# A change to a kernel

A Trainium2 kernel in raw Bass. Each change is traced through the code before it is run; then its result is given, and at the end why.

## The inputs

From the reference program:

~~~python
kernel_name = 'mk_decoder_preln_d4_seqx_r8_d52a82'
~~~

The reference program's inputs, by name, type and shape:

~~~text
x: float32 [8, 256, 128]
ctx_1024: float32 [8, 256, 128]
_lenS2: int32 [8]
L0_attn_W_q1: float32 [128, 128]
L0_attn_b_q1: float32 [128]
L0_attn_W_q2: float32 [128, 128]
L0_attn_b_q2: float32 [128]
L0_attn_W_k1: float32 [128, 128]
L0_attn_b_k1: float32 [128]
L0_attn_W_k2: float32 [128, 128]
L0_attn_b_k2: float32 [128]
L0_attn_W_v: float32 [128, 128]
L0_attn_b_v: float32 [128]
L0_attn_W_out: float32 [128, 128]
L0_attn_b_out: float32 [128]
L0_attn_ln_g: float32 [128]
L0_attn_ln_b: float32 [128]
L0_xattn_Wq: float32 [128, 128]
L0_xattn_bq: float32 [128]
L0_xattn_Wk: float32 [128, 128]
L0_xattn_bk: float32 [128]
L0_xattn_Wv: float32 [128, 128]
L0_xattn_bv: float32 [128]
L0_xattn_Wf: float32 [128, 128]
L0_xattn_bf: float32 [128]
L0_ffn_weight: float32 [128, 128]
L1_attn_attn_norm_w: float32 [128]
L1_attn_Wqkv_w: float32 [384, 128]
L1_attn_Wqkv_b: float32 [384]
L1_attn_attn_out_w: float32 [128, 128]
L1_attn_attn_out_b: float32 [128]
L1_attn_normf_w: float32 [128]
L1_attn_m_in_w: float32 [4, 772, 128]
L1_attn_m_conv_w: float32 [4, 512, 4]
L1_attn_m_conv_b: float32 [4, 512]
L1_attn_m_dt_bias: float32 [4, 4]
L1_attn_m_A_log: float32 [4, 4]
L1_attn_m_D: float32 [4, 4]
L1_attn_m_norm_w: float32 [4, 256]
L1_attn_m_out_w: float32 [4, 128, 256]
L1_attn_fc1_w: float32 [512, 128]
L1_attn_fc2_w: float32 [128, 256]
L1_attn_final_norm_w: float32 [128]
L1_xattn_w_proj: float32 [128, 128]
L1_xattn_b_proj: float32 [128]
L1_ffn_wf: float32 [128, 128]
L1_ffn_uf: float32 [128, 128]
L1_ffn_bf: float32 [128]
L1_ffn_wi: float32 [128, 128]
L1_ffn_ui: float32 [128, 128]
L1_ffn_bi: float32 [128]
L1_ffn_wc: float32 [128, 128]
L1_ffn_uc: float32 [128, 128]
L1_ffn_bc: float32 [128]
L1_ffn_wo: float32 [128, 128]
L1_ffn_uo: float32 [128, 128]
L1_ffn_bo: float32 [128]
L1_ffn_in_c: float32 [128]
L2_attn_time_decay: float32 [128]
L2_attn_time_first: float32 [128]
L2_attn_Wk_t: float32 [128, 128]
L2_attn_Wv_t: float32 [128, 128]
L2_attn_Wr_t: float32 [128, 128]
L2_attn_Wk_c: float32 [512, 128]
L2_attn_Wv_c: float32 [128, 512]
L2_attn_Wr_c: float32 [128, 128]
L2_attn_ln1_g: float32 [128]
L2_attn_ln1_b: float32 [128]
L2_attn_ln2_g: float32 [128]
L2_attn_ln2_b: float32 [128]
L2_attn_mix_k: float32 [128]
L2_attn_mix_v: float32 [128]
L2_attn_mix_r: float32 [128]
L2_attn_cmix_k: float32 [128]
L2_attn_cmix_r: float32 [128]
L2_xattn_Wq: float32 [128, 1024]
L2_xattn_Wk: float32 [128, 1024]
L2_xattn_Wv: float32 [128, 1024]
L2_xattn_Wo: float32 [1024, 128]
L2_xattn_q_norm_w: float32 [64]
L2_xattn_k_norm_w: float32 [64]
L2_ffn_Wg: float32 [128, 8]
L2_ffn_W1: float32 [8, 128, 256]
L2_ffn_b1: float32 [8, 256]
L2_ffn_W2: float32 [8, 256, 128]
L2_ffn_b2: float32 [8, 128]
L3_attn_Wqkvg: float32 [512, 128]
L3_attn_bqkvg: float32 [512]
L3_attn_wave_frequency: float32 [16]
L3_attn_wave_damping: float32 [16]
L3_attn_wave_phase: float32 [16]
L3_attn_field_coupling: float32 [16, 16]
L3_attn_Wout: float32 [128, 128]
L3_attn_bout: float32 [128]
L3_xattn_Wq: float32 [128, 128]
L3_xattn_bq: float32 [128]
L3_xattn_Wk: float32 [128, 128]
L3_xattn_bk: float32 [128]
L3_xattn_Wv: float32 [128, 128]
L3_xattn_bv: float32 [128]
L3_xattn_Wo: float32 [128, 128]
L3_xattn_bo: float32 [128]
L3_ffn_Wr: float32 [128, 8]
L3_ffn_W1: float32 [8, 128, 512]
L3_ffn_b1: float32 [8, 512]
L3_ffn_W2: float32 [8, 512, 128]
L3_ffn_b2: float32 [8, 128]
L3_ffn_fw1: float32 [128, 512]
L3_ffn_fb1: float32 [512]
L3_ffn_fw2: float32 [512, 128]
L3_ffn_fb2: float32 [128]
~~~

## The kernel

This version passes the check below. Parts that the changes do not touch are left out, as marked.

~~~python
import numpy as np
import concourse.bass as bass
import concourse.mybir as mybir
from concourse.alu_op_type import AluOpType as ALU
from contextlib import ExitStack
F32 = mybir.dt.float32
BF16 = mybir.dt.bfloat16
I32 = mybir.dt.int32
ACT = mybir.ActivationFunctionType
AXX = mybir.AxisListType.X
B, S, D = 8, 256, 128
P = 128
HALVES = S // P
NT = B * HALVES
T = B * S
H = 16
HD = D // H
HW = 64
# ... lines 19 to 21 left out
BANK = 512
QUARTERS = T // BANK
M_LAYERS, D_INNER, D_STATE, H_SSM, D_CONV = 4, 256, 128, 4, 4
HP = D_INNER // H_SSM
# ... lines 26 to 28 left out
E8 = 8
MOE2_H = 256
MOE3_H = 512
CAP = max(int(1.25 * (1024 * 2 / E8)), 4)
# ... lines 33 to 67 left out
    return sum(c for _, c in pack)
# ... lines 69 to 73 left out
    def up(self, *what):
        self.count += self.step
        key = (self.k.stage, *what)
        assert self.k.counting or self.table[key] == self.count, key
        assert not self.k.counting or key not in self.table, key
        self.table[key] = self.count
        if self.engine:
            self.k.latest[self.engine] = self.sem, self.count
        return self.sem, self.step
    def at(self, *what):
        return self.of(self.k.stage, *what)
# ... lines 85 to 89 left out
class Signals:
    def __init__(self, k):
        of = lambda engine: lambda name: Signal(k, name, 1, engine)
        sig = of("tensor")
        self.scored, self.compared, self.turned, self.summed = sig("scored"), sig("compared"), sig("turned"), sig("summed")
        self.projected, self.spread, self.multiplied, self.rolled = sig("projected"), sig("spread"), sig("multiplied"), sig("rolled")
        sig = of("vector")
        self.stats, self.moments, self.variance, self.rstd = sig("stats"), sig("moments"), sig("variance"), sig("rstd")
        self.normed, self.flat_v, self.maxed, self.added = sig("normed"), sig("flat_v"), sig("maxed"), sig("added")
        self.cut, self.divided, self.flip_v, self.vector = sig("cut"), sig("divided"), sig("flip_v"), sig("vector")
        self.biased, self.formed = sig("biased"), sig("formed")
        sig = of("scalar")
        self.deviation, self.flat_s, self.weighed, self.flip_s = sig("deviation"), sig("flat_s"), sig("weighed"), sig("flip_s")
        self.stacked, self.lowered, self.scalar, self.gated = sig("stacked"), sig("lowered"), sig("scalar"), sig("gated")
        self.scaled = sig("scaled")
        sig = of("gpsimd")
        self.pool, self.preset, self.placed = sig("pool"), sig("preset"), sig("placed")
        sig = lambda name, step: Signal(k, name, step)
        self.loaded = {n: sig(f"loaded_{n}", 16) for n in
# ... lines 109 to 114 stand in the diff
        return self.loaded[name].sem, 16
class Null:
    def made(self, *args, **kw):
# ... lines 118 to 124 stand in the diff
    return k.ctx.enter_context(k.nc.sbuf_tensor(name, shape, dt))
def carve(k, name, cols, dt):
    words = cols if dt == F32 else (cols + 1) // 2
    buf, at, size = k.arenas[name]
    assert at + words <= size, (name, at, words, size)
    k.arenas[name] = (buf, at + words, size)
    ap = buf[:, at:at + words]
    return ap if dt == F32 else ap.bitcast(dt)
def tmp(k, cols, dt=F32):
    return carve(k, "scratch", cols, dt)
def tmp2(k, cols, dt=F32):
    return carve(k, "early", cols, dt)
def tmp3(k, cols, dt=F32):
    return carve(k, "l2", cols, dt)
def allocate(k, nc, ctx, dram):
    k.nc, k.ctx, k.dram, k.signals, k.stage, k.counting, k.latest = nc, ctx, dram, [], -1, True, {}
    sizes = {r: sum(columns(c) for _, c, where in PACKS if where == r) for r in ("keep", "early", "late")}
    keep = sb(k, "w_keep", [P, sizes["keep"]])
    early = sb(k, "w_early", [P, max(sizes["early"], sizes["late"])])
    k.w, k.pack_dst = {}, {}
    at = {"keep": 0, "early": 0, "late": 0}
# ... lines 146 to 152 left out
        at[region] = o
    k.w["upto2"] = keep[:, P:3 * P]
    k.X, k.XN = sb(k, "X", [P, NT, D]), sb(k, "XN", [P, NT, D])
    k.XNT, k.CT, k.CX = sb(k, "XNT", [P, T]), sb(k, "CT", [P, T]), sb(k, "CX", [P, NT, D])
# ... lines 157 to 166 left out
    k.bank = [ctx.enter_context(nc.psum_tensor(f"bank{i}", [P, BANK], F32)) for i in range(8)]
# ... lines 168 to 170 left out
def join(k, e):
    for last in k.ended:
        e.wait_ge(*last)
# ... lines 174 to 179 left out
def variance_dve(k, dve, tag):
    s, (m0, m1, v0, v1) = k.s, (k.stats[:, :, n] for n in (1, 4, 2, 5))
    spread, total, var = k.moments[:, 0, :], k.moments[:, 1, :], k.moments[:, 2, :]
    dve.tensor_tensor(spread, m0, m1, ALU.subtract).then_inc(*s.moments.up(tag, "spread"))
# ... lines 184 to 211 left out
def shift_dve(k, dve, tag):
    total = k.moments[:, 1, :]
# ... lines 214 to 218 left out
def all_normed(k, e, tag):
    e.wait_ge(*normed(k, tag, NT - 3))
    e.wait_ge(*normed(k, tag, NT - 1))
# ... lines 222 to 268 left out
def turned_act(k, act, tag, dst, quarters=(1, 3)):
    s = k.s
    for q in quarters:
        act.wait_ge(*s.turned.at(tag, q))
        act.activation(dst(q), k.bank[q][:, :], ACT.Copy).then_inc(*s.flat_s.up(tag, q))
# ... lines 274 to 278 left out
def quarter(buf, q):
    return buf[:, q * BANK:(q + 1) * BANK]
# ... lines 281 to 299 left out
def product_pe(k, pe, tag, lhs, weight, made, pieces=1):
# ... lines 301 to 326 left out
def mm(pe, out, lhsT, rhs, start=True, stop=True):
    return pe.matmul(out, lhsT, rhs, start=start, stop=stop, skip_group_check=True)
class OnePass:
# ... lines 330 to 333 left out
        self.turned = [tmp(k, BANK) for _ in range(lag[1] + 1)]
# ... lines 335 to 344 left out
        s, bank = self.k.s, self.k.bank[g % 3]
# ... lines 346 to 353 left out
        s, bank, ex = self.k.s, self.k.bank[3], self.expo[g % len(self.expo)]
# ... lines 355 to 380 left out
    def exponential_act(self, act, g):
# ... lines 382 to 385 left out
        for t in range(HALVES):
            a = act.activation(self.expo[g % n][:, t * S:(t + 1) * S], self.k.bank[g % 3][:, t * S:(t + 1) * S], ACT.Exp,
                               bias=self.neg[g % len(self.neg)][:, t:t + 1])
# ... lines 389 to 415 left out
        self.expo, self.turned, self.accs = many(4, tmp, BANK), many(6, tmp, BANK), many(8, tmp3, S)
        self.vals = many(2, tmp3, HALVES * H * self.WIDTH)
        self.neg, self.inverse = many(4, tmp, HALVES), many(2, tmp, H)
        self.place = {}
# ... lines 420 to 486 left out
        bank, n = self.bank(piece), self.number[piece]
# ... lines 488 to 552 left out
        bank, bias = self.bank(piece), k.w["a_bias_bc"]
# ... lines 554 to 609 left out
    def lower_act(self, act, q):
        s = self.k.s
        act.wait_ge(*s.summed.at("v", q))
        if q >= 8:
            act.wait_ge(*s.projected.at("G1", q // 4 - 2))
        act.activation(self.accs[q % 8], self.k.bank[5][:, q % 2 * S:(q % 2 + 1) * S], ACT.Copy).then_inc(*s.lowered.up("acc", q))
# ... lines 616 to 636 left out
    def pool(self, pool):
        s = self.k.s
        for b in range(B):
            for t in range(HALVES):
                pool.wait_ge(*s.biased.at(f"F{t}", b))
                if b:
                    pool.wait_ge(*s.projected.at(f"K{t}11", b - 1))
                self.product(pool, 1, t).then_inc(*s.pool.up("kron", b, t))
# ... lines 645 to 647 left out
    core = Product(k)
# ... lines 649 to 677 left out
    def pool(e):
        join(k, e)
        for n, name in enumerate(("a_q1", "a_q2", "a_k1", "a_k2", "a_v")):
            m = e.tensor_tensor(core.wsum[:, n * D:(n + 1) * D], w[name], w["ident"], ALU.add)
        m.then_inc(*s.pool.up("wsum"))
        for x in core.vals:
            m = e.memset(x, 1.0)
        m.then_inc(*s.preset.up("ones"))
        core.pool(e)
        all_normed(k, e, "pre")
        product_pool(k, e, "out", k.X, w["a_bout_bc"], lambda q: [])
    return dict(tensor=pe, vector=dve, scalar=act, gpsimd=pool)
# ... lines 690 to 692 left out
    core = OnePass(k, 1, 1, (1, 1))
    bias, gate = tmp(k, 1), [tmp(k, BANK) for _ in range(2)]
# ... lines 695 to 765 left out
        d3 = lambda ap: ap.rearrange("p (j d) -> p j d", d=D)
# ... lines 767 to 796 left out
    def pool(e):
        join(k, e)
        e.wait_ge(*s.loaded_at("ctx_tok"))
        all_normed(k, e, "pre")
        for q in range(QUARTERS):
            tiles = k.X[:, 4 * q:4 * q + 4, :]
            e.tensor_tensor(tiles, tiles, k.CX[:, 4 * q:4 * q + 4, :], ALU.add).then_inc(*s.preset.up("context", q))
    return dict(tensor=pe, vector=dve, scalar=act, gpsimd=pool)
# ... lines 805 to 825 left out
    return dict(tensor=pe, vector=dve, scalar=act)
# ... lines 827 to 833 left out
    def __init__(self, k, qsrc, ksrc, projection, value, weight, dst, guarded=False):
        self.k, self.qsrc, self.ksrc, self.projection, self.value = k, qsrc, ksrc, projection, value
        self.weight, self.dst, self.guarded = weight, dst, guarded
# ... lines 837 to 858 left out
        kind, b = (("project", r + 3), ("value", r + 1), ("turn 0", r - 1), ("turn 1", r - 1), (None, 0), ("back", r - 1), ("out", r - 1),
                   ("neg", r + 1))[i]
        there = kind is not None and 0 <= b < B
        if there and self.projection is None and kind in ("project", "value"):
# ... lines 863 to 915 left out
        k, s, bank = self.k, self.k.s, self.k.bank[7]
        if self.other(p) is None:
            return
        kind, b = self.other(p)
# ... lines 920 to 930 left out
        elif kind in ("turn 0", "turn 1"):
# ... lines 932 to 1002 left out
        kind, b = self.other(p) or (None, 0)
# ... lines 1004 to 1012 left out
        elif kind in ("turn 0", "turn 1"):
# ... lines 1014 to 1074 left out
        up, at = (lambda n: s.pool.up("cut", b, n)), (lambda n: s.pool.at("cut", b, n))
# ... lines 1076 to 1106 left out
        pool.tensor_tensor(tiles, tiles, bias_bc.unsqueeze(1).to_broadcast([P, 4, D]), ALU.add).then_inc(*self.k.s.preset.up("bias", q))
# ... lines 1108 to 1127 left out
    core = Narrow(k, k.XNT, k.CT, None, None, w["c_proj"], k.X)
# ... lines 1129 to 1160 left out
    def sync(e):
        join(k, e)
        core.sync(e)
    return dict(tensor=pe, vector=dve, scalar=act, gpsimd=pool, sync=sync)
def guarded_attention(k):
    s, w = k.s, k.w
    core = Narrow(k, k.XNT, k.CT, (w["y_wq"], w["y_wk"], w["y_bq"], w["y_bk"]), (k.CT, w["y_wv"], w["y_bv_bc"]), w["y_wo"], k.X, True)
# ... lines 1168 to 1184 left out
    def pool(e):
        join(k, e)
        need(k, e, "l3x", "l2x", "l2f")
        core.preset_pool(e)
        for b in range(B):
            core.cut_pool(e, b)
            if b == 1:
                for q in range(QUARTERS):
                    core.bias_pool(e, q, w["y_bo_bc"])
    def sync(e):
        join(k, e)
        core.sync(e)
    return dict(tensor=pe, vector=dve, scalar=act, gpsimd=pool, sync=sync)
# ... lines 1198 to 1200 left out
    core = Narrow(k, HT, HT, (w["s_wq"], w["s_wk"], w["s_bq"], w["s_bk"]), (HT, w["s_wv"], w["s_bv_bc"]), w["s_wo"], k.XN)
# ... lines 1202 to 1243 left out
    def pool(e):
        join(k, e)
        need(k, e, "l1")
        core.preset_pool(e)
        for b in range(B):
            core.cut_pool(e, b)
            if b == 1:
                all_normed(k, e, "pre")
                for q in range(QUARTERS):
                    core.bias_pool(e, q, w["s_bo_bc"])
    def sync(e):
        join(k, e)
        core.sync(e)
    return dict(tensor=pe, vector=dve, scalar=act, gpsimd=pool, sync=sync)
# ... lines 1258 to 1271 left out
        s, (z, w, w2, sm) = self.k.s, self.bufs
        at = lambda n: s.vector.at("soft", tag, n)
        up = lambda n: s.vector.up("soft", tag, n)
# ... lines 1275 to 1285 left out
        s, (z, w, w2, sm) = self.k.s, self.bufs
# ... lines 1287 to 1291 left out
        s, (z, w, w2, sm) = self.k.s, self.bufs
        n = 6 + len(self.SERIES)
        at = lambda n: s.vector.at("soft", tag, n)
        up = lambda n: s.vector.up("soft", tag, n)
# ... lines 1296 to 1307 left out
class StateSpace:
# ... lines 1309 to 1321 left out
        self.upto = k.w["upto"]
    def weight(self, u, n):
        return self.k.w[f"m{u // B}_{n}"]
# ... lines 1325 to 1353 left out
        at = [x[0] for x in bank(n)].index(kind) - len(bank(n)) + len(uses)
# ... lines 1355 to 1369 left out
        s, b, bank = self.k.s, u % B, self.k.bank[0]
# ... lines 1371 to 1377 left out
        s, b, bank, taps = self.k.s, u % B, self.k.bank[1], self.taps[u // B]
# ... lines 1379 to 1390 left out
        s, b, bank = self.k.s, u % B, self.k.bank[1]
# ... lines 1392 to 1396 left out
        s, (_, a3) = self.k.s, self.sizes(u)
        bank = self.k.bank[2]
# ... lines 1399 to 1412 left out
    def overlap_pe(self, pe, u):
        s, bank, xc = self.k.s, self.k.bank[3], self.xc(u)
        pe.wait_ge(*s.gated.at("bc", u))
        self.freed(pe, self.small_bank, u + 1, "g")
        BT, CT = xc[:, 2, :], xc[:, 3, :]
# ... lines 1418 to 1421 left out
        s, bank, xc = self.k.s, self.k.bank[4], self.xc(u)
# ... lines 1423 to 1447 left out
        s, bank = self.k.s, self.k.bank[3]
# ... lines 1449 to 1460 left out
        s, bank, r = self.k.s, self.k.bank[2], self.roots(u)
# ... lines 1462 to 1469 left out
        s, bank, z = self.k.s, self.k.bank[2], self.Z[u % 7]
# ... lines 1471 to 1548 left out
        s, bank, g = self.k.s, self.k.bank[3], self.gm[u % 2]
# ... lines 1550 to 1564 left out
        s, (dt3, _) = self.k.s, self.sizes(u)
# ... lines 1566 to 1572 left out
        s, y, bank = self.k.s, self.y[u % 2], self.k.bank[7]
# ... lines 1574 to 1643 left out
        s, (_, a3) = self.k.s, self.sizes(u)
# ... lines 1645 to 1689 left out
        bias = lambda c: self.weight(u, "cb")[:, c:c + 1]
# ... lines 1691 to 1752 left out
        pool.tensor_tensor(second, second, self.two(self.off[u % 2]), ALU.add).then_inc(*s.pool.up("sum", u))
        pool.wait_ge(*s.pool.at("sum", u))
        pool.tensor_tensor(z, y, z, ALU.mult).then_inc(*s.pool.up("gated", u))
# ... lines 1756 to 1789 left out
    def sync(self, sp):
        k = self.k
        dram = k.dram["taps"]
        for layer in range(M_LAYERS):
            src = bass.AP(dram.tensor, dram.offset + layer * D_CONV * SUMMED, [[0, P], [1, D_CONV * SUMMED]])
            sp.dma_start(self.taps[layer], src).then_inc(*k.s.loaded[f"taps{layer}"].up(layer))
def state_space(k):
    core = StateSpace(k)
# ... lines 1798 to 1809 left out
    def pool(e):
        join(k, e)
        need(k, e, "mamba")
        core.pool(e)
    def sync(e):
        join(k, e)
        core.sync(e)
    return dict(tensor=pe, vector=dve, scalar=act, gpsimd=pool, sync=sync)
def gated_mlp(k):
    s, w = k.s, k.w
    G = tmp(k, DFF // P * T).rearrange("p (c t) -> p c t", t=T)
    gate, scaled = [tmp(k, BANK) for _ in range(2)], tmp(k, D)
    d3 = lambda ap: ap.rearrange("p (j d) -> p j d", d=D)
# ... lines 1823 to 1880 left out
    def pool(e):
        join(k, e)
        e.tensor_scalar(scaled, w["ident"], ALPHA, None, ALU.mult).then_inc(*s.pool.up("scaled"))
    return dict(tensor=pe, vector=dve, scalar=act, gpsimd=pool)
# ... lines 1885 to 1897 left out
        row = lambda cols: tmp(k, cols)[0:H, :]
        self.alpha, self.damp, self.sum = row(1), row(1), row(1)
# ... lines 1900 to 1905 left out
        up = lambda n: s.cut.up("wave", n)
        at = lambda n: s.cut.at("wave", n)
# ... lines 1908 to 1960 left out
    bank = lambda b, n: k.bank[b % 2 * 3 + n]
    d3 = lambda ap: ap.rearrange("p (j d) -> p j d", d=D)
# ... lines 1963 to 1994 left out
            e.tensor_tensor(cell[(b + 1) % 2], f, cell[b % 2], ALU.mult).then_inc(*s.vector.up("kept", b))
# ... lines 1996 to 2036 left out
    def pool(e):
        join(k, e)
        e.memset(k.kern_zero[:, :], 0.0).then_inc(*s.preset.up("kernel edge"))
    def sync(e):
        e.wait_ge(*s.formed.at("wave kernels"))
        e.dma_start(k.kern_dram[:, P:P + S], k.kern[:, :]).then_inc(*s.kernels_out.up("kernels"))
        e.wait_ge(*s.preset.at("kernel edge"))
        e.dma_start(k.kern_dram[:, 0:P], k.kern_zero[:, :]).then_inc(*s.kernels_out.up("edge"))
# ... lines 2045 to 2307 left out
class Wide:
# ... lines 2309 to 2605 left out
    def lower_act(self, act, p):
        s, (b, w) = self.k.s, divmod(p, NWIDE)
        act.wait_ge(*s.summed.at("v", p))
        if w == 0 and b >= 2:
            act.wait_ge(*s.projected.at("B1", b - 2))
        act.activation(self.OT[b % 2][:, w * S:(w + 1) * S], self.k.bank[4][:, 0:S], ACT.Copy).then_inc(*s.lowered.up("o", p))
# ... lines 2612 to 2660 left out
    def pool(self, pool):
# ... lines 2662 to 2668 left out
        for b in range(B):
# ... lines 2670 to 2678 left out
            rows = self.keep_rows[b % 2].rearrange("p (n c m) -> p n c m", n=4, c=HALVES)
# ... lines 2680 to 2682 left out
def wide_attention(k):
# ... lines 2684 to 2704 left out
    def pool(e):
        join(k, e)
        stage.pool(e)
    def sync(e):
        join(k, e)
        e.dma_start(stage.lens_i, k.dram["lens"]).then_inc(*s.loaded["lens"].up("lens"))
        e.dma_start(stage.pairs, k.dram["pairs"][:, 0:NWIDE * P]).then_inc(*s.loaded["pairs"].up("pairs"))
        e.dma_start(stage.heads_of, k.dram["pairs"][:, NWIDE * P:NWIDE * P + 32]).then_inc(*s.loaded["heads_of"].up("heads_of"))
    return dict(tensor=pe, vector=dve, scalar=act, gpsimd=pool, sync=sync)
class Mixture:
# ... lines 2715 to 2728 left out
    def e3(self, ap):
        return ap.rearrange("p (i e) -> p i e", e=E8)
    def logits_pe(self, pe):
        k, s = self.k, self.k.s
        for i in range(NT):
            m = mm(pe, k.bank[4][:, i * E8:(i + 1) * E8], k.XNT[:, i * P:(i + 1) * P], self.wr)
        m.then_inc(*s.projected.up("logits"))
    def up_pe(self, pe, job):
        k, s = self.k, self.k.s
        expert, q = self.jobs[job]
        w1 = self.experts[expert][0]
        for c in range(self.chunks):
            n = job * self.chunks + c
            if n >= 4:
                pe.wait_ge(*self.raised(*divmod(n - 4, self.chunks)))
            mm(pe, k.bank[n % 4][:, :], w1[:, c * P:(c + 1) * P], quarter(k.XNT, q)).then_inc(*s.multiplied.up("up", job, c))
    def down_pe(self, pe, job):
        k, s = self.k, self.k.s
        w2, buf, bank = self.experts[self.jobs[job][0]][2], self.hidden[job % len(self.hidden)], k.bank[6 + job % 2]
        if job >= 2:
            pe.wait_ge(*s.added.at("down", job - 2))
        for c in range(max(0, self.chunks - 2), self.chunks):
            pe.wait_ge(*self.raised(job, c))
        for j in range(4):
            for c in range(self.chunks):
                m = mm(pe, bank[:, j * P:(j + 1) * P], buf[:, c * BANK + j * P:c * BANK + (j + 1) * P], w2[:, c * D:(c + 1) * D],
                       c == 0, c == self.chunks - 1)
        m.then_inc(*s.summed.up("down", job))
    def biases_pe(self, pe):
# ... lines 2758 to 2773 left out
    def relu_dve(self, dve, job):
        k, s = self.k, self.k.s
        buf, b1 = self.hidden[job % len(self.hidden)], self.experts[self.jobs[job][0]][1]
# ... lines 2777 to 2784 left out
    def route_dve(self, dve, done):
        k, s, e3 = self.k, self.k.s, self.e3
        bank, pr, sel, wgt, mx, sm, cmp_, eq = k.bank[4][:, 0:NT * E8], self.pr, self.sel, self.wgt, self.max, self.sum, self.cmp, self.eq
# ... lines 2788 to 2834 left out
    def down_dve(self, dve, job):
        k, s = self.k, self.k.s
        expert, q = self.jobs[job]
# ... lines 2838 to 2845 left out
        if expert == len(self.experts) - 1 and not self.ends:
            dve.wait_ge(*s.added.at("down", job))
# ... lines 2848 to 2852 left out
    def raise_act(self, act, job):
        k, s = self.k, self.k.s
        buf, b1 = self.hidden[job % len(self.hidden)], self.experts[self.jobs[job][0]][1]
        for c in range(self.chunks):
            if not self.on_dve(c):
                n = job * self.chunks + c
                act.wait_ge(*s.multiplied.at("up", job, c))
                if job >= len(self.hidden):
                    act.wait_ge(*s.summed.at("down", job - len(self.hidden)))
                act.activation(buf[:, c * BANK:(c + 1) * BANK], k.bank[n % 4][:, :], self.func,
                               bias=b1[:, c:c + 1]).then_inc(*s.gated.up("h", job, c))
    def turned_act(self, act):
        k, s = self.k, self.k.s
        for q in range(QUARTERS):
            act.wait_ge(*s.rolled.at("wt", q))
            act.activation(self.wt[0:E8, q * BANK:(q + 1) * BANK], k.bank[4 + q % 2][0:E8, :], ACT.Copy).then_inc(*s.lowered.up("wt", q))
def mixture(k):
    s, w = k.s, k.w
    C = MOE2_H // P
    weight = lambda e: lambda i: core.e3(core.wgt)[:, i, e:e + 1]
    experts = [(w["e_w1"][:, e * MOE2_H:(e + 1) * MOE2_H], w["e_b1"][:, e * C:(e + 1) * C], w["e_w2"][:, e * C * D:(e + 1) * C * D], weight(e))
# ... lines 2874 to 2888 left out
    def dve(e):
# ... lines 2890 to 2896 left out
        e.wait_ge(*s.formed.at("routed"))
        core.biases_dve(e)
        e.wait_ge(*s.added.at("b2", QUARTERS - 1))
        for job in range(len(core.jobs)):
            if job + core.depth < len(core.jobs):
                core.relu_dve(e, job + core.depth)
            core.down_dve(e, job)
    def act(e):
        table_act(k, e, ACT.Sqrt)
        join(k, e)
        need(k, e, "l2f")
        pre_norm_act(k, e, ACT.Exp)
        core.exponent_act(e)
        for job in range(core.depth):
            core.raise_act(e, job)
        core.turned_act(e)
# ... lines 2913 to 2974 stand in the diff
        pre_norm_dve(k, e)
        for _ in core.route_dve(e, "weights"):
# ... lines 2977 to 3002 stand in the diff
    T1 = tmp3(k, H * P).rearrange("p (h s) -> p h s", s=P)
    turned, CT, G = tmp(k, T), tmp(k, T), tmp(k, T)
    F, CV = (tmp(k, NT * D).rearrange("p (i d) -> p i d", d=D) for _ in range(2))
    pairs = [tmp(k, 2 * BANK) for _ in range(2)]
    cp, ct, cm = tmp(k, H)[0:H, :], tmp(k, H)[0:H, :], tmp(k, 1)[0:H, :]
    mix, u = tmp(k, D), tmp(k, H)
    by_tile = lambda a: a.rearrange("p (i n) -> p i n", n=P)
    Fv = F.rearrange("p (b t) (h d) -> p b t h d", t=HALVES, d=HD)
# ... lines 3011 to 3016 left out
    def sync(e):
        join(k, e)
        need(k, e, "l2x", "l2f")
        e.wait_ge(*s.kernels_out.last())
        e.dma_start(T0[:, :, :], diag(P, 0, S)).then_inc(*s.kernels_in.up("first"))
        e.dma_start(T1[1:P, :, :], diag(P - 1, 1, P)).then_inc(*s.kernels_in.up("second"))
        e.dma_start(T1[0:1, :, :], diag(1, 1, P)).then_inc(*s.kernels_in.up("third"))
    def pe(e):
# ... lines 3025 to 3037 left out
        e.transpose(k.bank[6][0:H, 0:H], cp, w["ident"][0:H, 0:H]).then_inc(*s.rolled.up("coupling"))
        e.wait_ge(*s.lowered.at("coupling"))
        mm(e, k.bank[7][:, 0:H], w["head_rows"][0:H, :], ct).then_inc(*s.spread.up("coupling"))
        for q in range(QUARTERS):
            bank = k.bank[2 + q % 2]
            if q >= 2:
                e.wait_ge(*s.gated.at("sigmoid", q - 2))
            mm(e, bank[:, :], w["v_wg"], quarter(k.XNT, q)).then_inc(*s.projected.up("gate", q))
# ... lines 3046 to 3048 left out
        for n, (t, h0) in enumerate(ROUNDS):
            bank = k.bank[4 + n % 2]
            if n >= 2:
                e.wait_ge(*(s.flip_s.at("field", n - 2) if n % 2 else s.flip_v.at("field", n - 2)))
# ... lines 3053 to 3057 left out
            m.then_inc(*s.multiplied.up("field", n))
        turn_pe(k, e, "field", lambda i: CV[:, i, :], lambda i: s.flip_s.at("field", 3))
        for q in range(QUARTERS):
# ... lines 3061 to 3063 left out
            mm(e, bank[:, :], w["v_wq"], quarter(k.XNT, q)).then_inc(*s.projected.up("q", q))
            bank = k.bank[6 + q % 2]
            if q >= 2:
                e.wait_ge(*s.formed.at("wave", q - 2))
# ... lines 3068 to 3141 left out
    def act(e):
# ... lines 3143 to 3151 left out
        e.wait_ge(*s.rolled.at("coupling"))
        e.activation(ct, k.bank[6][0:H, 0:H], ACT.Copy).then_inc(*s.lowered.up("coupling"))
        e.wait_ge(*s.spread.at("coupling"))
        e.activation(u, k.bank[7][:, 0:H], ACT.Copy).then_inc(*s.stacked.up("coupling"))
        for q in range(QUARTERS):
            e.wait_ge(*s.projected.at("gate", q))
            e.activation(quarter(G, q), k.bank[2 + q % 2][:, :], ACT.Sigmoid, bias=w["v_bg"]).then_inc(*s.gated.up("sigmoid", q))
        for n in (1, 3):
            t, h0 = ROUNDS[n]
            e.wait_ge(*s.multiplied.at("field", n))
            if n == 3:
                e.wait_ge(*s.flip_v.at("field", 2))
            e.activation(CVv[:, t, h0:h0 + 8, :, :], k.bank[4 + n % 2][:, :].rearrange("p (h b d) -> p h b d", h=8, d=HD), ACT.Copy).then_inc(*s.flip_s.up("field", n))
# ... lines 3165 to 3169 left out
    def pool(e):
        join(k, e)
        e.wait_ge(*s.kernels_in.at("third"))
        e.tensor_copy(T0[:, :, S - 1:S], T0[:, :, S - 2:S - 1])
        e.tensor_copy(T1[:, :, P - 1:P], T1[:, :, P - 2:P - 1]).then_inc(*s.placed.up("last"))
        all_normed(k, e, "pre")
        product_pool(k, e, "out", k.X, w["v_bo_bc"], lambda q: [])
    return dict(tensor=pe, vector=dve, scalar=act, gpsimd=pool, sync=sync)
def opening(k):
    s = k.s
    def load(e, name):
        e.dma_start(k.pack_dst[name], k.dram["pack_" + name]).then_inc(*s.loaded[name].up(name))
    def sync(e):
        e.dma_start(k.X[:, :, :], k.dram["x"]).then_inc(*s.loaded["x"].up("x"))
        load(e, "consts")
        e.dma_start(k.SEL[:, :, :], k.dram["sel"]).then_inc(*s.loaded["sel"].up("sel"))
        load(e, "l0")
        e.dma_start(k.CT[:, :], k.dram["ctx_feat"]).then_inc(*s.loaded["ctx_feat"].up("ctx_feat"))
        e.dma_start(k.CX[:, :, :], k.dram["ctx_tok"]).then_inc(*s.loaded["ctx_tok"].up("ctx_tok"))
        for name in ("l1", "mamba", "l1b", "l2", "l3a", "l3x"):
            load(e, name)
    def dve(e):
# ... lines 3192 to 3195 left out
        e.tensor_copy(k.IDB[:, :], k.w["ident"]).then_inc(*s.vector.up("identity"))
    def pe(e):
        e.wait_ge(*s.loaded_at("sel"))
# ... lines 3199 to 3201 left out
    def pool(e):
        e.memset(k.ONE[:, :], 1.0).then_inc(*s.preset.up("one"))
        need(k, e, "l0", "consts")
    return dict(sync=sync, vector=dve, scalar=act, gpsimd=pool, tensor=pe)
def load_wide(k):
    def sync(e):
        join(k, e)
        for name in ("l2x", "l2f"):
            e.dma_start(k.pack_dst[name], k.dram["pack_" + name]).then_inc(*k.s.loaded[name].up(name))
    return dict(sync=sync)
def load_late(k):
    def sync(e):
# ... lines 3214 to 3227 stand in the diff
        k.stage, k.arenas = number, dict(k.whole)
        if fresh:
            k.ended = [last for engine, last in k.latest.items() if before.get(engine) != last]
            before = dict(k.latest)
        fresh = stage not in (load_wide, load_late)
        for name, program in stage(k).items():
            engines(name, program)
def build(nc, dram):
# ... lines 3236 to 3241 stand in the diff
        k.parts_dram = [nc.dram_tensor(f"parts_{n}", [P, 6 * S], BF16, kind="Internal").ap() for n in range(2)]
        walk(k, lambda name, program: program(Null()))
        k.counting = False
        k.latest = {}
        for signal in k.signals:
            signal.count = 0
        block = ctx.enter_context(nc.Block())
        on = {"tensor": block.tensor, "vector": block.vector, "scalar": block.scalar, "gpsimd": block.gpsimd, "sync": block.sync}
# ... lines 3250 to 3259 left out
def kernel(**inputs):
# ... lines 3261 to 3320 left out
    vals.update(z_wr=g[a + "Wr"], z_w1=g[a + "W1"].transpose(1, 0, 2).reshape(P, -1), z_b1=col(g[a + "b1"].ravel()),
                z_w2=np.concatenate([chunks(w) for w in g[a + "W2"]], 1), z_b2=g[a + "b2"], z_fw1=g[a + "fw1"],
                z_fb1=col(g[a + "fb1"]), z_fw2=chunks(g[a + "fw2"]), z_fb2_bc=rep(g[a + "fb2"]))
# ... lines 3324 to 3336 left out
    sel = np.zeros((P, H, P), mybir.dt.np(BF16))
# ... lines 3338 to 3347 left out
    dram = {k: nc.dram_tensor(k, v.shape, mybir.dt.from_np(v.dtype), kind="ExternalInput").ap() for k, v in arrays.items()}
    dram["out"] = nc.dram_tensor("out", (P, NT, D), F32, kind="ExternalOutput").ap()
# ... lines 3350 to 3353 left out
~~~

## The check

Each version is built for the chip and then run in the instruction-level simulator with its race detector on. The run must end, and the outputs must be finite and agree with the reference within bounds. A version can fail by a data race, a semaphore race, a deadlock, NaN or inf, wrong values, a read of memory that it has not written, or a refusal by the build. The simulator fills memory that was never written with NaN and refuses most reads of bytes that still belong to an earlier tile.

## Change 1, to the kernel above

~~~diff
--- before.py
+++ after.py
@@ -109,6 +109,10 @@
                        ["x", "sel", "ctx_feat", "ctx_tok", "lens", "pairs", "heads_of", "taps0", "taps1", "taps2", "taps3"] + [n for n, _, _ in PACKS]}
         self.parts_out, self.stacks_in = sig("parts_out", 16), [sig(f"stack_{n}_in", 16) for n in range(3)]
         self.kernels_out, self.kernels_in, self.stored = sig("kernels_out", 16), sig("kernels_in", 16), sig("stored", 16)
+        self.cleared = sig("cleared", 16)
+        self.sent, self.results_out = ([sig(f"{name}_{n}", 16) for n in range(2)] for name in ("sent", "results_out"))
+        self.slots_in = [sig(f"slots_{n}_in", 16) for n in range(E8)]
+        self.fetched_in = [[sig(f"fetched_{n}_{q}_in", 16) for q in range(QUARTERS)] for n in range(2)]
     def loaded_stack(self, n):
         return self.stacks_in[n]
     def loaded_at(self, name):
@@ -118,7 +122,7 @@
         return self
     matmul = transpose = activation = tensor_tensor = tensor_scalar = scalar_tensor_tensor = tensor_copy = made
     tensor_reduce = tensor_tensor_scan = reciprocal = memset = bn_stats = bn_aggr = dma_start = then_inc = wait_ge = made
-    tensor_tensor_reduce = made
+    tensor_tensor_reduce = indirect_dma_start = made
 class Kernel:
     pass
 def sb(k, name, shape, dt=F32):
@@ -2913,62 +2917,175 @@
         for job in range(core.depth, len(core.jobs)):
             core.raise_act(e, job)
     return dict(tensor=pe, vector=dve, scalar=act)
+SLOTS = 3 * P
+KEPT = E8 * SLOTS
+TURNED_AWAY = 4 * KEPT
+BLOCKS = [(0, P), (P, P), (2 * P, CAP - 2 * P)]
 def capped_mixture(k):
     s, w = k.s, k.w
     C = MOE3_H // P
-    el, keep, inc, rank, live, lost = (tmp(k, NT) for _ in range(6))
-    weight = lambda e: lambda i: core.e3(core.wgt)[:, i, e:e + 1]
-    experts = [(w["z_w1"][:, e * MOE3_H:(e + 1) * MOE3_H], w["z_b1"][:, e * C:(e + 1) * C], w["z_w2"][:, e * C * D:(e + 1) * C * D], weight(e))
-               for e in range(E8)]
-    experts.append((w["z_fw1"], w["z_fb1"], w["z_fw2"], lambda i: lost[:, i:i + 1]))
-    core = Mixture(k, experts, MOE3_H, ACT.Gelu, w["z_wr"], w["z_b2"], ALU.max, 5, True)
+    fallback = [(w["z_fw1"], w["z_fb1"], w["z_fw2"], None)]
+    core = Mixture(k, fallback, MOE3_H, ACT.Gelu, w["z_wr"], w["z_b2"], ALU.max, 1, True)
+    hidden = core.hidden
+    w1 = lambda e, c: w["z_w1"][:, e * MOE3_H + c * P:e * MOE3_H + (c + 1) * P]
+    w2 = lambda e, c: w["z_w2"][:, (e * C + c) * D:(e * C + c + 1) * D]
+    b1 = lambda e, c: w["z_b1"][:, e * C + c:e * C + c + 1]
+    el, inc, over, live, lost, total = (tmp(k, NT) for _ in range(6))
+    place = [tmp(k, NT) for _ in range(2)]
+    index = [tmp(k, NT).bitcast(I32) for _ in range(2)]
+    share = [tmp(k, NT) for _ in range(2)]
+    rank, kept, slot, same = (tmp(k, NT * E8).rearrange("p (i e) -> p i e", e=E8) for _ in range(4))
+    first_slot = tmp(k, E8)
+    zero = tmp(k, D)
+    away = tmp(k, NT * D).rearrange("p (i d) -> p i d", d=D)
+    rows = tmp3(k, E8 * SLOTS).rearrange("p (e b d) -> p e b d", b=3, d=D)
+    turned = tmp3(k, E8 * CAP)
+    ys = [tmp3(k, SLOTS) for _ in range(2)]
+    fetched = [k.CX[:, :, :], k.CT[:, :].rearrange("p (i d) -> p i d", d=D)]
+    sent, results = k.dram["sent"], k.dram["results"]
+    d3 = lambda ap: ap.rearrange("p (j d) -> p j d", d=D)
+    every = lambda ap: ap.unsqueeze(2).to_broadcast([P, NT, E8])
+    def logits_pe(pe):
+        for c in range(C):
+            for i in range(4 * c, 4 * c + 4):
+                m = mm(pe, k.bank[4][:, i * E8:(i + 1) * E8], k.XNT[:, i * P:(i + 1) * P], w["z_wr"])
+            if c == C - 1:
+                m.then_inc(*s.projected.up("logits"))
+            mm(pe, k.bank[c][:, :], w["z_fw1"][:, c * P:(c + 1) * P], quarter(k.XNT, 0)).then_inc(*s.multiplied.up("up", 0, c))
     def cap_pe(pe):
         for e in range(E8):
-            pe.wait_ge(*s.vector.at("chosen", e))
-            if e:
-                pe.wait_ge(*s.vector.at("rank", e - 1))
-            mm(pe, k.bank[5][:, 0:NT], w["upto"], el)
-            mm(pe, k.bank[5][:, NT:2 * NT], w["ones"], el).then_inc(*s.projected.up("rank", e))
-    def cap_dve(dve):
-        sel, wgt, bank = core.e3(core.sel), core.e3(core.wgt), k.bank[5]
-        dve.memset(live, 1.0).then_inc(*s.vector.up("live", -1))
-        for e in range(E8):
-            up = lambda n: s.vector.up("cap", e, n)
-            at = lambda n: s.vector.at("cap", e, n)
-            dve.wait_ge(*s.vector.at("live", e - 1))
-            dve.tensor_tensor(el, sel[:, :, e], live, ALU.mult).then_inc(*s.vector.up("chosen", e))
-            dve.wait_ge(*s.projected.at("rank", e))
-            dve.tensor_copy(rank, bank[:, NT:2 * NT]).then_inc(*up(0))
-            dve.wait_ge(*at(0))
-            dve.tensor_tensor_scan(inc, w["ones"][:, 0:NT], rank, 0.0, ALU.mult, ALU.add).then_inc(*up(1))
-            dve.wait_ge(*at(1))
-            dve.tensor_tensor(rank, inc, rank, ALU.subtract).then_inc(*up(2))
-            dve.wait_ge(*at(2))
-            dve.tensor_tensor(rank, rank, bank[:, 0:NT], ALU.add).then_inc(*s.vector.up("rank", e))
-            dve.wait_ge(*s.vector.at("rank", e))
-            dve.scalar_tensor_tensor(out=keep, in0=rank, scalar=float(CAP), in1=el, op0=ALU.is_le, op1=ALU.mult).then_inc(*up(3))
-            dve.wait_ge(*at(3))
-            dve.tensor_tensor(wgt[:, :, e], wgt[:, :, e], keep, ALU.mult).then_inc(*up(4))
-            dve.tensor_tensor(el, el, keep, ALU.subtract).then_inc(*up(5))
-            dve.wait_ge(*at(5))
-            dve.tensor_tensor(live, live, el, ALU.subtract).then_inc(*s.vector.up("live", e))
-        dve.wait_ge(*s.vector.at("live", E8 - 1))
-        dve.tensor_tensor(wgt, wgt, live.unsqueeze(2).to_broadcast([P, NT, E8]), ALU.mult)
-        dve.tensor_scalar(lost, live, -1.0, 1.0, ALU.mult, ALU.add).then_inc(*s.formed.up("routed"))
+            bank = k.bank[5 - e % 2]
+            pe.wait_ge(*s.vector.at("scanned", e))
+            if e >= 2:
+                pe.wait_ge(*s.vector.at("rank", e - 2))
+            mm(pe, bank[:, 0:NT], w["ones"], inc, True, False)
+            mm(pe, bank[:, 0:NT], w["after"], el, False, True).then_inc(*s.projected.up("rank", e))
+    def fallback_down_pe(pe, job):
+        bank = k.bank[6 + job % 2]
+        if job >= 2:
+            pe.wait_ge(*s.lowered.at("fallback", job - 2))
+        for c in (C - 2, C - 1):
+            pe.wait_ge(*s.gated.at("h", job, c))
+        for j in range(4):
+            for c in range(C):
+                m = mm(pe, bank[:, j * P:(j + 1) * P], hidden[job % 2][:, c * BANK + j * P:c * BANK + (j + 1) * P],
+                       w["z_fw2"][:, c * D:(c + 1) * D], c == 0, c == C - 1)
+        m.then_inc(*s.summed.up("down", job))
+    def slots_pe(pe, e):
+        bank = k.bank[4 + e % 2]
+        pe.wait_ge(*s.slots_in[e].at("rows"))
+        pe.wait_ge(*(s.flip_v.at("slots", e - 2) if e >= 2 else s.added.at("b2", e + 2)))
+        for b, (at, n) in enumerate(BLOCKS):
+            m = pe.transpose(bank[:, at:at + n], rows[0:n, e, b, :], w["ident"][0:n, 0:n])
+        m.then_inc(*s.rolled.up("slots", e))
+    def up_pe(pe, e):
+        pe.wait_ge(*s.flip_v.at("slots", e))
+        for c in range(C):
+            pe.wait_ge(*(s.gated.at("expert", e - 1, c) if e else s.gated.at("h", QUARTERS - 1, c)))
+            mm(pe, k.bank[c][:, 0:CAP], w1(e, c), turned[:, e * CAP:(e + 1) * CAP]).then_inc(*s.multiplied.up("expert", e, c))
+    def down_pe(pe, e):
+        bank = k.bank[6 + e % 2]
+        pe.wait_ge(*(s.divided.at("expert", e - 2) if e >= 2 else s.lowered.at("fallback", e + 2)))
+        for c in (C - 2, C - 1):
+            pe.wait_ge(*s.gated.at("expert", e, c))
+        for b, (at, n) in enumerate(BLOCKS):
+            for c in range(C):
+                m = mm(pe, bank[0:n, b * D:(b + 1) * D], hidden[e % 2][:, c * CAP + at:c * CAP + at + n], w2(e, c), c == 0, c == C - 1)
+        m.then_inc(*s.summed.up("expert", e))
     def pe(e):
         join(k, e)
         need(k, e, "l3f")
         pre_norm_pe(k, e)
         all_flat(k, e, "pre")
-        core.logits_pe(e)
-        for job in range(core.depth):
+        logits_pe(e)
+        core.up_pe(e, 1)
+        fallback_down_pe(e, 0)
+        cap_pe(e)
+        fallback_down_pe(e, 1)
+        core.biases_pe(e)
+        for job in (2, 3):
             core.up_pe(e, job)
-        cap_pe(e)
-        core.biases_pe(e)
-        for job in range(len(core.jobs)):
-            if job + core.depth < len(core.jobs):
-                core.up_pe(e, job + core.depth)
-            core.down_pe(e, job)
+            fallback_down_pe(e, job)
+        slots_pe(e, 0)
+        slots_pe(e, 1)
+        up_pe(e, 0)
+        for n in range(E8):
+            if n + 2 < E8:
+                slots_pe(e, n + 2)
+            if n + 1 < E8:
+                up_pe(e, n + 1)
+            down_pe(e, n)
+    def cap_dve(dve):
+        sel = core.e3(core.sel)
+        dve.memset(live, 1.0).then_inc(*s.vector.up("live", -1))
+        for e in range(E8):
+            dve.wait_ge(*s.vector.at("live", e - 1))
+            if e:
+                dve.wait_ge(*s.projected.at("rank", e - 1))
+            dve.tensor_tensor(el, sel[:, :, e], live, ALU.mult).then_inc(*s.vector.up("chosen", e))
+            dve.wait_ge(*s.vector.at("chosen", e))
+            dve.tensor_tensor_scan(inc, w["ones"][:, 0:NT], el, 0.0, ALU.mult, ALU.subtract).then_inc(*s.vector.up("scanned", e))
+            if e:
+                rank_dve(dve, e - 1)
+            dve.wait_ge(*s.projected.at("rank", e))
+            dve.scalar_tensor_tensor(out=over, in0=k.bank[5 - e % 2][:, 0:NT], scalar=-float(CAP), in1=el, op0=ALU.is_lt,
+                                     op1=ALU.mult).then_inc(*s.vector.up("over", e))
+            dve.wait_ge(*s.vector.at("over", e))
+            dve.tensor_tensor(live, live, over, ALU.subtract).then_inc(*s.vector.up("live", e))
+        rank_dve(dve, E8 - 1)
+        dve.wait_ge(*s.vector.at("live", E8 - 1))
+    def rank_dve(dve, e):
+        dve.tensor_copy(rank[:, :, e], k.bank[5 - e % 2][:, 0:NT]).then_inc(*s.vector.up("rank", e))
+    def places_dve(dve):
+        up, at = lambda n: s.vector.up("place", n), lambda n: s.vector.at("place", n)
+        wgt = core.e3(core.wgt)
+        dve.tensor_tensor(kept, core.e3(core.sel), every(live), ALU.mult).then_inc(*up("kept"))
+        dve.tensor_scalar(lost, live, -1.0, 1.0, ALU.mult, ALU.add).then_inc(*up("lost"))
+        dve.wait_ge(*s.vector.at("rank", E8 - 1))
+        dve.wait_ge(*s.pool.at("first slots"))
+        dve.tensor_tensor(slot, first_slot.unsqueeze(1).to_broadcast([P, NT, E8]), rank, ALU.subtract).then_inc(*up("slot"))
+        dve.wait_ge(*at("slot"))
+        dve.tensor_tensor(slot, slot, kept, ALU.mult).then_inc(*up("own"))
+        dve.wait_ge(*at("own"))
+        dve.tensor_reduce(place[1], slot, AXX, ALU.max).then_inc(*up("larger"))
+        dve.tensor_reduce(total, slot, AXX, ALU.add).then_inc(*up("total"))
+        dve.wait_ge(*at("total"))
+        dve.tensor_tensor(place[0], total, place[1], ALU.subtract).then_inc(*up("smaller"))
+        dve.wait_ge(*at("smaller"))
+        for n in range(2):
+            dve.scalar_tensor_tensor(out=index[n], in0=lost, scalar=float(TURNED_AWAY), in1=place[n], op0=ALU.mult, op1=ALU.add).then_inc(*s.formed.up("index", n))
+        dve.tensor_tensor(wgt, wgt, every(live), ALU.mult).then_inc(*s.formed.up("routed"))
+    def shares_dve(dve):
+        wgt = core.e3(core.wgt)
+        dve.wait_ge(*s.formed.at("routed"))
+        for n in range(2):
+            up, at = lambda x: s.vector.up("share", n, x), lambda x: s.vector.at("share", n, x)
+            if n:
+                dve.wait_ge(*s.vector.at("share", 0, "sum"))
+            dve.tensor_tensor(same, slot, every(place[n]), ALU.is_equal).then_inc(*up("same"))
+            dve.wait_ge(*at("same"))
+            dve.tensor_tensor(same, same, wgt, ALU.mult).then_inc(*up("own"))
+            dve.wait_ge(*at("own"))
+            dve.tensor_reduce(share[n], same, AXX, ALU.add).then_inc(*up("sum"))
+    def fallback_dve(dve):
+        dve.wait_ge(*s.added.at("b2", QUARTERS - 1))
+        for i in range(NT):
+            o = dve.scalar_tensor_tensor(out=k.X[:, i, :], in0=w["z_fb2_bc"], scalar=lost[:, i:i + 1], in1=k.X[:, i, :], op0=ALU.mult, op1=ALU.add)
+        o.then_inc(*s.added.up("fallback bias"))
+        dve.wait_ge(*s.added.at("fallback bias"))
+        for q in range(QUARTERS):
+            dve.wait_ge(*s.lowered.at("fallback", q))
+            for i in range(4 * q, 4 * q + 4):
+                o = dve.scalar_tensor_tensor(out=k.X[:, i, :], in0=away[:, i, :], scalar=lost[:, i:i + 1], in1=k.X[:, i, :], op0=ALU.mult, op1=ALU.add)
+            o.then_inc(*s.added.up("fallback", q))
+    def turned_dve_(dve, e):
+        dve.wait_ge(*s.rolled.at("slots", e))
+        dve.tensor_copy(turned[:, e * CAP:(e + 1) * CAP], k.bank[4 + e % 2][:, 0:CAP]).then_inc(*s.flip_v.up("slots", e))
+    def result_dve(dve, e):
+        dve.wait_ge(*s.summed.at("expert", e))
+        if e >= 2:
+            dve.wait_ge(*s.results_out[(e - 2) // (E8 - 1)].at("rows", e - 2))
+        dve.tensor_copy(ys[e % 2], k.bank[6 + e % 2][:, 0:SLOTS]).then_inc(*s.divided.up("expert", e))
     def dve(e):
         join(k, e)
         need(k, e, "l3f")
@@ -2977,26 +3094,90 @@
             pass
         e.wait_ge(*s.formed.at("weights"))
         cap_dve(e)
+        places_dve(e)
+        shares_dve(e)
         core.biases_dve(e)
-        e.wait_ge(*s.added.at("b2", QUARTERS - 1))
-        for i in range(NT):
-            o = e.scalar_tensor_tensor(out=k.X[:, i, :], in0=w["z_fb2_bc"], scalar=lost[:, i:i + 1], in1=k.X[:, i, :], op0=ALU.mult, op1=ALU.add)
-        o.then_inc(*s.added.up("fallback"))
-        e.wait_ge(*s.added.at("fallback"))
-        for job in range(len(core.jobs)):
-            core.down_dve(e, job)
+        fallback_dve(e)
+        turned_dve_(e, 0)
+        turned_dve_(e, 1)
+        for n in range(E8):
+            if n + 2 < E8:
+                turned_dve_(e, n + 2)
+            result_dve(e, n)
+        e.wait_ge(*s.vector.at("share", 1, "sum"))
+        for n in range(2):
+            for q in range(QUARTERS):
+                e.wait_ge(*s.fetched_in[n][q].at("rows"))
+                e.wait_ge(*(s.added.at("result", 0, q) if n else s.added.at("fallback", q)))
+                for i in range(4 * q, 4 * q + 4):
+                    o = e.scalar_tensor_tensor(out=k.X[:, i, :], in0=fetched[n][:, i, :], scalar=share[n][:, i:i + 1], in1=k.X[:, i, :],
+                                               op0=ALU.mult, op1=ALU.add)
+                o.then_inc(*s.added.up("result", n, q))
+    def lower_act(act, job):
+        act.wait_ge(*s.summed.at("down", job))
+        act.activation(away[:, 4 * job:4 * job + 4, :], d3(k.bank[6 + job % 2][:, :]), ACT.Copy).then_inc(*s.lowered.up("fallback", job))
     def act(e):
         table_act(k, e, ACT.Sqrt)
         join(k, e)
         need(k, e, "l3f")
         pre_norm_act(k, e, ACT.Exp)
         core.exponent_act(e)
-        for job in range(core.depth):
+        core.raise_act(e, 0)
+        core.raise_act(e, 1)
+        lower_act(e, 0)
+        lower_act(e, 1)
+        core.turned_act(e)
+        for job in (2, 3):
             core.raise_act(e, job)
-        core.turned_act(e)
-        for job in range(core.depth, len(core.jobs)):
-            core.raise_act(e, job)
-    return dict(tensor=pe, vector=dve, scalar=act)
+            lower_act(e, job)
+        for n in range(E8):
+            for c in range(C):
+                e.wait_ge(*s.multiplied.at("expert", n, c))
+                e.wait_ge(*(s.summed.at("expert", n - 2) if n >= 2 else s.summed.at("down", n + 2)))
+                e.activation(hidden[n % 2][:, c * CAP:(c + 1) * CAP], k.bank[c][:, 0:CAP], ACT.Gelu, bias=b1(n, c)).then_inc(*s.gated.up("expert", n, c))
+    def pool(e):
+        join(k, e)
+        e.memset(zero, 0.0).then_inc(*s.preset.up("zero"))
+        for n in range(E8):
+            m = e.memset(first_slot[:, n:n + 1], float(n * SLOTS - 1))
+        m.then_inc(*s.pool.up("first slots"))
+        for n in range(2):
+            m = e.memset(fetched[n], 0.0)
+        m.then_inc(*s.preset.up("fetched"))
+        e.wait_ge(*s.cleared.at("slots"))
+        all_normed(k, e, "pre")
+        for n in range(2):
+            e.wait_ge(*s.formed.at("index", n))
+            for i in range(NT):
+                e.indirect_dma_start(sent, bass.IndirectOffsetOnAxis(ap=index[n][:, i:i + 1], axis=0), k.XN[:, i, :], None,
+                                     bounds_check=KEPT - 1, oob_is_err=False).then_inc(*s.sent[n].up("rows", i))
+        e.wait_ge(*s.preset.at("fetched"))
+        for n in range(2):
+            e.wait_ge(*s.results_out[n].at("rows", E8 - 2 + n))
+            for i in range(NT):
+                q, j = divmod(i, 4)
+                e.indirect_dma_start(fetched[n][:, i, :], None, results, bass.IndirectOffsetOnAxis(ap=index[n][:, i:i + 1], axis=0),
+                                     bounds_check=KEPT - 1, oob_is_err=False).then_inc(*s.fetched_in[n][q].up(*(("rows",) if j == 3 else ("row", j))))
+    def sync(e):
+        join(k, e)
+        e.wait_ge(*s.preset.at("zero"))
+        by_block = lambda ap: ap.rearrange("(b p) d -> p b d", p=P)
+        e.dma_start(by_block(sent), zero.unsqueeze(1).to_broadcast([P, KEPT // P, D])).then_inc(*s.cleared.up("slots"))
+        for n in range(E8):
+            if n < 2:
+                e.wait_ge(*s.sent[n].at("rows", NT - 1))
+            e.dma_start(rows[:, n, :, :], by_block(sent[n * SLOTS:(n + 1) * SLOTS, :])).then_inc(*s.slots_in[n].up("rows"))
+        for n in range(E8):
+            y, at = ys[n % 2].rearrange("p (b d) -> p b d", d=D), n * SLOTS
+            out = s.results_out[n // (E8 - 1)]
+            e.wait_ge(*s.divided.at("expert", n))
+            e.dma_start(by_block(results[at:at + 2 * P, :]), y[:, 0:2, :]).then_inc(*out.up("block", n))
+            e.dma_start(results[at + 2 * P:at + CAP, :], y[0:CAP - 2 * P, 2, :]).then_inc(*out.up("rows", n))
+        for q in range(QUARTERS):
+            e.wait_ge(*s.added.at("result", 1, q))
+            e.dma_start(k.dram["out"][:, 4 * q:4 * q + 4, :], k.X[:, 4 * q:4 * q + 4, :]).then_inc(*s.stored.up("out", q))
+        e.wait_ge(*s.stored.at("out", QUARTERS - 1))
+    return dict(tensor=pe, vector=dve, scalar=act, gpsimd=pool, sync=sync)
 def wave(k):
     s, w = k.s, k.w
     T0 = tmp3(k, H * S).rearrange("p (h s) -> p h s", s=S)
@@ -3214,14 +3395,8 @@
         join(k, e)
         e.dma_start(k.pack_dst["l3f"], k.dram["pack_l3f"]).then_inc(*k.s.loaded["l3f"].up("l3f"))
     return dict(sync=sync)
-def closing(k):
-    def sync(e):
-        join(k, e)
-        e.dma_start(k.dram["out"], k.X[:, :, :]).then_inc(*k.s.stored.up("out"))
-        e.wait_ge(*k.s.stored.at("out"))
-    return dict(sync=sync)
 STAGES = [opening, product_attention, context_attention, sign_product, heads_of_hybrid, state_space, gated_mlp, raw_attention,
-          recurrence, load_wide, time_mixing, wide_attention, load_late, mixture, wave, guarded_attention, capped_mixture, closing]
+          recurrence, load_wide, time_mixing, wide_attention, load_late, mixture, wave, guarded_attention, capped_mixture]
 def walk(k, engines):
     fresh, k.tables, before, k.ended = True, 0, {}, []
     for number, stage in enumerate(STAGES):
@@ -3236,6 +3411,8 @@
     ctx = ExitStack()
     with ctx:
         dram["wave_kernels"] = nc.dram_tensor("wave_kernels", [H, P + S], F32, kind="Internal").ap()
+        for name in ("sent", "results"):
+            dram[name] = nc.dram_tensor(name, [KEPT, D], F32, kind="Internal").ap()
         k = Kernel()
         allocate(k, nc, ctx, dram)
         k.kern_dram = dram["wave_kernels"]
~~~

### Trace

1. Hunks in order.
- `Signals` gains `cleared`, `sent[2]`, `results_out[2]`, `slots_in[8]`, `fetched_in[2][4]`, all step 16: 1+2+2+8+8 = 21 semaphores.
- `Null` learns `indirect_dma_start`.
- `capped_mixture` is rewritten. Dense experts become scatter to DRAM `sent`, per-expert matmuls over CAP = 320 slots, rows stored to `results`, then a gather into `CX`/`CT`. It touches banks 0-7, `hidden`, `turned`, `ys` and `rows`.
- `closing` goes; the output DMA moves into the stage, per quarter.
- `build` adds two [3072, 128] DRAM tensors.

2. Is the rank arithmetic right? `tensor_tensor_scan(inc, ones, el, 0.0, mult, subtract)` gives minus the running count over tiles. `w["ones"]` sums it over partitions. `w["after"]` adds back later tokens of the same tile, if it is strictly-later; its definition lies in left-out lines. The bank then holds minus the inclusive rank r. `is_lt -320` marks r > 320, and `live` drops those, as the old `is_le CAP` code did. The slot is e*384 - 1 + r, so r = 1 gives e*384 and r = 320 gives e*384 + 319. In range.

3. Do turned-away tokens stay out? With live = 0, `kept` is 0 and both places are 0, so index = 12288 > `KEPT - 1` = 3071 and the scatter and gather skip it. `fetched` is preset to 0.0 and `share` is 0 because `wgt` is multiplied by live. A kept token with place 0 matches many zero entries of `slot`, but `wgt` is zero at those not selected. Values hold.

4. Ranking loop, banks 5 and 4. e=0: bank 5; e=1: bank 4; e=2: bank 5 after `vector.at("rank", 0)`. DVE's `over` 0 precedes `rank` 0 on the same queue, so both reads are finished. `el` and `inc` are rewritten only after `projected.at("rank", e - 1)`. At e=7 the last copy is in bank 4, and `places_dve` waits for `rank` 7 before `routed`. The same-engine reads (`slot`, `total`, `index`) each have a wait on the producer. No hole found.

5. PE order against ACT and DVE for a cycle. PE: logits with up 0, up 1, down 0, ranking, down 1, biases, jobs 2 and 3. ACT: raise 0, raise 1, lower 0, lower 1, turned, jobs 2 and 3. `up_pe(1)` needs `gated h 0`, available from raise 0. `lower_act(1)` needs `down 1`, after the ranking, which needs only DVE and ACT's earlier exponent. Job 2's raise waits `summed down 0`. Assuming `hidden` has two entries (constructor left out), no cycle appears.

6. Expert loop on PE. `slots_pe(0)` waits `added b2 2`, and e=1 waits `b2 3`; e=2 waits `flip_v` 0. DVE runs turned 0, 1, then 2, result 0, 3, result 1, matching PE's slots 2, up 1, down 0. `down_pe` 0 waits `lowered fallback 2` for bank 6, e=2 waits `divided 0`. ACT's `hidden[n % 2]` waits `summed down n+2`, then `summed expert n-2`. Closed.

7. Does the 64-row third block read unwritten memory? `result_dve` copies `bank[:, 0:384]`, and partitions 64-127 of columns 256-383 are not written by the expert. Fallback jobs 2 and 3 wrote all of banks 6 and 7, so the bytes are finite, and the store takes only `y[0:CAP - 2 * P, 2, :]`. `results` rows past 320 of an expert stay unwritten, but no index names them.

8. DRAM ordering. `zero` is set before the clear; scatters wait `cleared`. Expert 0's rows are read after `sent[0]` only, while `sent[1]` scatters may run. Place 1 is the larger slot of two, so it cannot lie in expert 0, provided two experts are selected per token. By actual address this is disjoint; a whole-tensor view would object, and the printed lines do not decide. Likewise the first gather starts after experts 0-6, while expert 7 is stored: the smaller place is never expert 7.

9. Semaphores whose wait covers the whole set: `sent[n]` is waited at 16*16 = 256, its final count; `slots_in[e]` at 16, one DMA each; `fetched_in[n][q]` at 64, all four; `stored` at 64, all four; `results_out[0]` by Pool at 7*32 = 224, final; `results_out[1]` at 32, final.

10. The remaining wait is in `result_dve`: `if e >= 2: dve.wait_ge(*s.results_out[(e - 2) // (E8 - 1)].at("rows", e - 2))`. For e = 2..7 the index is 0, so values are 32, 64, ..., 192 on one semaphore whose final count is 224. Which increments can be outstanding at e=2? Sync does: wait `divided 0`; `block 0`, `rows 0`; wait `divided 1`; `block 1`, `rows 1`. Sync has no wait for expert 0's stores before issuing expert 1's.

11. DVE raises `divided 1` in `result_dve(1)`, before the e=2 wait. So up to 64 increments from four DMAs may be in flight while DVE waits for 32. Is anything else ordering them? Both pairs are on the sync queue, but the Trainium skill's DMA page says completion is not FIFO per issuing engine, and that with two DMAs in flight on one semaphore the wait can pass on the later DMA's engine completions. `rows` has 64 partitions and `block` 128, all spread over engines that finish independently. Thus 32 can be reached with part of `block 1` and `rows 1` standing in for part of `block 0`.

12. What follows: `dve.tensor_copy(ys[0], ...)` may then overwrite `ys[0]` while `block 0` or `rows 0` still reads it. The same at e=3 (wait 64, up to 96 issued) and e=7 (wait 192, up to 224). Does the PE wait help? `summed expert 2` depends on `divided 0`, not on the stores. No line closes it.

13. Tail: each quarter's store waits `added result 1 q`, gathers wait `preset fetched` and the stores, and the last wait covers all four. The `l2` arena takes 3072+2560+768 = 6400 words; its size is in left-out lines.

14. Weighing: arithmetic, banks and engine order hold as far as printed. The fault is the intermediate wait on `results_out[0]`, meetable by different stores' increments from e=2; the `ys` overwrite is its consequence. A conservative view of the indirect accesses is a weaker chance of a data race. The forecast is a semaphore race at `result_dve(2)`.

Verdict before the run: it fails with a semaphore race (chance of passing: 24 in 100).

### Result

The version failed with a semaphore race.

~~~text
SemaphoreRace: DVE (I-28791) waits for semaphore $166 results_out_0 >= 32, which can be met by SP (I-29275) (incremented it to 16), SP (I-29276) (incremented it to 32) and also by SP (I-29278) (incremented it to 48), SP (I-29279) (incremented it to 64): on hardware the wait may pass after either.
~~~

## Trying a fix

Steps 10 to 12 found this fault. The wait for `results_out_0 >= 32` is `result_dve(2)`; I-29275 and I-29276 are expert 0's two stores, while I-29278 and I-29279 are expert 1's. Each `ys` buffer needs its own semaphore, and the first gather then needs both.

~~~diff
--- before.py
+++ after.py
@@ -3085,5 +3085,5 @@
         dve.wait_ge(*s.summed.at("expert", e))
         if e >= 2:
-            dve.wait_ge(*s.results_out[(e - 2) // (E8 - 1)].at("rows", e - 2))
+            dve.wait_ge(*s.results_out[e % 2].at("rows", e - 2))
         dve.tensor_copy(ys[e % 2], k.bank[6 + e % 2][:, 0:SLOTS]).then_inc(*s.divided.up("expert", e))
     def dve(e):
@@ -3155,4 +3155,6 @@
         for n in range(2):
             e.wait_ge(*s.results_out[n].at("rows", E8 - 2 + n))
+            if n == 0:
+                e.wait_ge(*s.results_out[1].at("rows", E8 - 3))
             for i in range(NT):
                 q, j = divmod(i, 4)
@@ -3170,5 +3172,5 @@
         for n in range(E8):
             y, at = ys[n % 2].rearrange("p (b d) -> p b d", d=D), n * SLOTS
-            out = s.results_out[n // (E8 - 1)]
+            out = s.results_out[n % 2]
             e.wait_ge(*s.divided.at("expert", n))
             e.dma_start(by_block(results[at:at + 2 * P, :]), y[:, 0:2, :]).then_inc(*out.up("block", n))
~~~

Expert e's stores follow `divided` e, hence the DVE wait for expert e - 2 on that semaphore. Pool waits for 128 on the even one and 96 on the odd one; expert 7's increments follow the counted 96. No semaphore is added. The remaining risk is a data race hidden so far: expert 7's store beside the first gather, if indirect accesses count as whole tensors. Chance of passing: 66 in 100.

The patched version passed the check.

The run confirms the parity semaphores and Pool's added wait together; no hunk ran alone, and the patched version was not run on a chip. The patch cures the fault and gives up nothing: the first gather may still overlap expert 7's stores. "Each `ys` buffer needs its own semaphore" is too strong: a Sync wait for each pair before the next would also order the increments. The data race feared in the forecast was not reported.

## Why change 1 failed

An increment that a wait did not count is safe if it is ordered after the wait or after the increments that were counted; expert 1's were ordered after neither. The Trainium skill's DMA page gives the hardware reason: each engine finishes on its own. Before the change no store left from a recycled buffer here; the single output store was waited for in full. By that page a chip could overwrite `ys[0]` while a store still reads it; not run.

The trace in hindsight. Steps 10 to 12 decided it, and they hold: the waits for 32 at `e` = 2 and 192 at `e` = 7, and the final 224, agree with the code of the failing version.

Step 8's doubt concerns expert 0's rows being loaded while `sent[1]` scatters may run, and the first gather starting before expert 7's store has ended. The patched version keeps both overlaps and passed, so the checker does not object. That settles nothing about the chip.

Steps 2, 5 and 13 rested on left-out lines: the definition of `w["after"]`, the length of `hidden`, the size of the `l2` arena. The passing run makes a fault there unlikely.

To carry over. When a wait for at least a count covers only some of the increments that reach its semaphore, check that each increment a wait does not count is ordered after that wait or after the increments it counts; otherwise a later DMA's increments can meet a partial count even when one queue issues them all.
